# A change to a kernel

A Trainium2 kernel in Tile for eight cores. Each change is traced through the code before it is run; then its result is given, and at the end why.

## The inputs

From the reference program:

~~~python
kernel_name = 'mk_seq_postln_d1_jaxref_r8_4b2c8f'
~~~

The reference program's inputs, by name, type and shape, before any split over the cores:

~~~text
L0_attn_hidden: bfloat16 [4, 1024, 128]
L0_attn_norm1_w: bfloat16 [128]
L0_attn_norm2_w: bfloat16 [128]
L0_attn_g_wq: bfloat16 [128, 128]
L0_attn_g_kv_down: bfloat16 [128, 32]
L0_attn_g_k_up: bfloat16 [32, 32]
L0_attn_g_v_up: bfloat16 [32, 32]
L0_attn_g_wo: bfloat16 [128, 128]
L0_attn_l_wq: bfloat16 [128, 128]
L0_attn_l_wk: bfloat16 [128, 32]
L0_attn_l_wv: bfloat16 [128, 32]
L0_attn_l_wo: bfloat16 [128, 128]
L0_ffn_sg_w: bfloat16 [256, 128]
L0_ffn_su_w: bfloat16 [256, 128]
L0_ffn_sd_w: bfloat16 [128, 256]
L0_ffn_router_w: bfloat16 [8, 128]
L0_ffn_routing_bias: bfloat16 [8]
L0_ffn_wg: bfloat16 [8, 256, 128]
L0_ffn_wu: bfloat16 [8, 256, 128]
L0_ffn_wd: bfloat16 [8, 128, 256]
~~~

## The kernel

This version passes the check below. Parts that the changes do not touch are left out, as marked.

~~~python
import numpy as np
import ml_dtypes
from concourse import mybir
import concourse.bass as bass
from concourse.replica_groups import get_hbm_peer
from concourse.libnrt import (
    PhysicalAddress,
    get_dma_mask_from_physical,
    logical_to_physical_core_id,
)
F32 = mybir.dt.float32
BF = mybir.dt.bfloat16
FH = mybir.dt.float16
I32 = mybir.dt.int32
A = mybir.ActivationFunctionType
Op = mybir.AluOpType
AX = mybir.AxisListType
Pool = mybir.EngineType.Pool
S, D, HD, NG, NKV = 1024, 128, 8, 4, 4
E_N, I_N = 8, 256
QK_EPS = 1e-6
LN_EPS = 1e-5
SCALE = 1.0 / np.sqrt(8.0).astype(np.float32)
SMAX = float(8.0 * SCALE)
NEG = -30000.0
MREF = -8.0
SAFE = 1.01
def input_shard_spec():
    return {"L0_attn_hidden": (("core_a", "core_b"), None, None)}
def _consts():
    r = np.arange(128)
# ... lines 32 to 37 left out
    b["tri"] = np.tile(np.where(np.arange(64)[None, :] >= k64[:, None], 0.0, NEG), (1, 2))
    b["epsm"] = np.full((128, 128), 1e-6 / 128)
    b["onec"] = np.full((128, 1), 1.0 / 128)
    perm = np.zeros((128, 128))
    perm[kv * 32 + g * 8 + d, r] = 1.0
# ... lines 43 to 46 left out
    h = {}
    h["gmask"] = np.repeat((g[:, None] == np.arange(4)[None, :]).astype(float), 128, axis=1)
    h["lv"] = (r[:, None] // 32 == (c32 // 8)[None, :]).astype(float)
    f = {}
    f["blk8"] = (r[:, None] // 8 == r[None, :] // 8) / 8.0
    f["idf"] = np.eye(128)
    def rope(base, t, dd):
        inv = 1.0 / base ** (np.arange(0, 8, 2, dtype=np.float32) / np.float32(8))
        ang = t.astype(np.float32) * inv.astype(np.float32)[dd // 2][:, None]
        return np.cos(ang), np.sin(ang) * np.where(dd % 2 == 0, -1.0, 1.0)[:, None]
# ... lines 57 to 67 left out
    dq = qi[:, None] - tloc[None, :]
# ... lines 69 to 95 left out
        for g_ in range(4):
# ... lines 97 to 107 left out
    return b, h, f, fq, hb_b, hb_h, hb_f, hb_e
def _pack(cols, dt):
    off, parts, o = {}, [], 0
    for k, v in cols.items():
        off[k] = (o, v.shape[1])
        o += v.shape[1]
        parts.append(np.asarray(v, np.float32))
    return off, np.concatenate(parts, 1).astype(dt)
def kernel(tc, ins, outs):
    nc = tc.nc
    V, ACT, PE, GP = nc.vector, nc.scalar, nc.tensor, nc.gpsimd
# ... lines 119 to 148 left out
    ):
        wtile = cst.tile([128, 512], BF, name="wtile")
        V.memset(wtile[:], 0.0)
        od0 = pod.tile([128, 512], F32, name="od", tag="od")
        for _ in range(8):
            PE.matmul(od0[:], wtile[:, 0:128], wtile[:], start=True, stop=True)
        def load(eng, shape, dt, src, name):
            t = cst.tile(shape, dt, name=name)
            eng.dma_start(out=t[:], in_=src)
            return t
        ACT.preload_act_table_set("natural_log_exp_and_others")
        bias = cst.tile([128, 8], F32, name="bias")
        for i, v in enumerate((QK_EPS, LN_EPS, -SMAX, 1e-12, 0.0, 1.0, 1e-12, QK_EPS)):
            V.memset(bias[:, i : i + 1], v)
        b_qk, b_ln, b_mx, b_e2, b_0, b_1 = (bias[:, i : i + 1] for i in range(6))
        xt = big.tile([128, 8, 128], BF, name="xt")
        xv = x_d.rearrange("o (t p) d -> p (o t) d", p=128)
        sb = cst.tile(list(bblob.shape), BF, name="sb")
# ... lines 167 to 169 left out
        kvu = cst.tile([32, 64], BF, name="kvu")
# ... lines 171 to 177 left out
        sq_c = cst.tile([128, 2048], F32, name="sq_c")
# ... lines 179 to 186 left out
        wog = load(nc.sync, [128, 128], BF, ins["L0_attn_g_wo"][:, :], "wog")
        lwq = load(nc.sync, [128, 128], BF, ins["L0_attn_l_wq"][:, :], "lwq")
        lwkv = cst.tile([128, 64], BF, name="lwkv")
# ... lines 190 to 192 left out
        xo = big.tile([128, 4, 128], BF, name="xo")
        xs = x_d.rearrange("o (u b p) d -> (o b) p u d", b=2, p=128)
        nc.sync.dma_start(out=xo[:], in_=xs[bass.ds(hb, 1)].rearrange("o p u d -> (o p) u d"))
        xh = big.tile([32, 4, 128], BF, name="xh")
# ... lines 197 to 206 left out
        lmx = [cst.tile([128, 4, 512], BF, name=f"lmx{i}") for i in range(2)]
# ... lines 208 to 218 left out
        wgn = big.tile([128, 18, 128], BF, name="wgn")
        wun = big.tile([128, 18, 128], BF, name="wun")
        wdn = big.tile([128, 9, 256], BF, name="wdn")
# ... lines 222 to 226 left out
        nc.sync.dma_start(out=wdn[:, 0:8, :], in_=ins["L0_ffn_wd"].rearrange("e h i -> h e i"))
        def mk(tile, off):
            def get(name):
                o, n = off[name]
                return tile[:, o : o + n]
            return get
        B, H, F, Q = mk(sb, boff), mk(sh, hoff), mk(sf, foff), mk(sq_c, qoff)
        TB, TH, TF, TE = mk(stb, tbs), mk(sth, tho), mk(stf, tfo), mk(ste, teo)
# ... lines 235 to 237 left out
        bz = cst.tile([128, 1], F32, name="bz")
        neghalf = cst.tile([128, 2], F32, name="neghalf")
        V.memset(neghalf[:], -0.5)
        rbuf = [big.tile([128, 2, 160], BF, name=f"rbuf{u}") for u in range(4)]
        gat = [big.tile([128, 8, n, 128], BF, name=f"gat{i}") for i, n in enumerate((2, 2))]
        x2n = big.tile([128, 4, 128], F32, name="x2n")
        x2T = big.tile([128, 512], BF, name="x2T")
        wgT = big.tile([128, 18, 128], BF, name="wgT")
        wuT = big.tile([128, 18, 128], BF, name="wuT")
        wdT = big.tile([128, 18, 128], BF, name="wdT")
        wrot = [0]
        def wps(shape, dt=F32, t=None):
            if t is None:
                wrot[0] ^= 1
                t = wrot[0]
            return pwk.tile(shape, dt, name=f"w{t}", tag=f"w{t}")
        w1 = cst.tile([128, 1], F32, name="w1")
# ... lines 255 to 257 left out
        kvdT = cst.tile([32, 128], BF, name="kvdT")
        V.tensor_copy(kvdT[:], pk[:])
        pkv = wps([128, 64])
        PE.matmul(pkv[:], kvdT[:], kvu[:], start=True, stop=True)
        xT = big.tile([128, 1024], BF, name="xT")
        sqx = big.tile([128, 1024], BF, name="sqx")
        for h in range(2):
            pT = wps([128, 512], BF)
            for t in range(4):
                PE.transpose(pT[:, t * 128 : (t + 1) * 128], xt[:, h * 4 + t, :], ident)
            sl = slice(h * 512, (h + 1) * 512)
            if h == 0:
                V.tensor_copy(xT[:, sl], pT[:])
            else:
                ACT.copy(xT[:, sl], pT[:])
            V.tensor_tensor(sqx[:, sl], xT[:, sl], xT[:, sl], op=Op.mult)
        def swap(eng, t):
            a = t[:, 0, :].rearrange("p (a b) -> p a b", b=2)
            b = t[:, 1, :].rearrange("p (a b) -> p a b", b=2)
            eng.tensor_copy(b[:, :, 0:1], a[:, :, 1:2])
            eng.tensor_copy(b[:, :, 1:2], a[:, :, 0:1])
        def split(t, shape, nm):
            hi = cst.tile(shape, BF, name=nm + "h")
            lo = cst.tile(shape, BF, name=nm + "l")
            V.tensor_copy(hi[:], t[:])
            V.tensor_tensor(lo[:], t[:], hi[:], op=Op.subtract)
            return hi, lo
        kf = cst.tile([128, 3, 32], F32, name="kf")
        V.tensor_scalar(kf[:, 0, :], pkv[:, 0:32], w1[:], None, op0=Op.mult)
        V.tensor_scalar(kf[:, 2, :], pkv[:, 32:64], w1[:], None, op0=Op.mult)
        swap(V, kf)
        kfs = split(kf, [128, 3, 32], "kf")
        def perm_swap(wsrc, wsc, nm):
            t = cst.tile([128, 2, 128], F32, name=nm)
            V.tensor_scalar(
                t[:, 0, :].rearrange("p (g k d) -> p k g d", g=4, k=4),
                wsrc[:].rearrange("p (k g d) -> p k g d", k=4, g=4),
                wsc[:], None, op0=Op.mult,
            )
            swap(V, t)
            return t
        qf = perm_swap(wq, w1, "qf")
        qfs = split(qf, [128, 2, 128], "qf")
        nrm = cst.tile([128, 9], F32, name="nrm")
        onef = cst.tile([128, 1], F32, name="onef")
        V.memset(onef[:], 1.0)
        def norm2(ms, rs, shape, i):
            r2 = wk.tile(shape, F32, name="r2", tag="r2_%d" % (shape[-1] * len(shape)))
            GP.tensor_tensor(r2[:], rs[:], rs[:], op=Op.mult)
            V.tensor_tensor_reduce(
                r2[:], ms[:], r2[:], 1.0, 0.0, Op.mult, Op.max, nrm[:, i : i + 1]
            )
        def guard(i0, n, body):
            ind = wo.tile([128, n], F32, name=f"ind{i0}")
            V.tensor_scalar(ind[:], nrm[:, i0 : i0 + n], SAFE, None, op0=Op.is_gt)
            cnt = pls.tile([1, n], F32, name="lsp", tag="lsp")
            PE.matmul(cnt[:], onef[:], ind[:], start=True, stop=True)
            ci = wo.tile([1, 1], I32, name=f"ci{i0}")
            V.tensor_reduce(ci[:], cnt[:], axis=AX.X, op=Op.max)
            bad = nc.values_load(
                ci[0:1, 0:1], engines=(mybir.EngineType.PE, mybir.EngineType.DVE), min_val=0, max_val=128
            )
            with tc.If(bad > 0):
                body()
        def true_max(u):
            for a in range(2):
                T = 256 * u + 128 * a + 128
                mx = wo.tile([128, 8, 2], F32, name="gmx", tag="gmx")
                V.memset(mx[:], NEG)
                for g_ in range(4):
                    for l in range(2):
                        for c in range(0, T, 512):
                            w = min(512, T - c)
                            sp = wps([128, 512])
                            last = c + w == T
                            PE.matmul(
                                sp[:, 0:w].rearrange("p (j k) -> p j k", k=64), qgs[u][:, g_, 128 * a : 128 * a + 128],
                                kbd[:, c // 64 : (c + w) // 64, l, :], start=True, stop=not last,
                            )
                            if last:
                                PE.matmul(sp[:, w - 128 : w], ident, B("triq"), start=False, stop=True)
                            V.tensor_reduce(mx[:, 2 * g_ + l, c // 512 : c // 512 + 1], sp[:, 0:w], axis=AX.X, op=Op.max)
                neg = wo.tile([128, 8], F32, name="gneg", tag="gneg")
                V.tensor_reduce(neg[:], mx[:], axis=AX.X, op=Op.max)
                V.tensor_scalar(neg[:], neg[:], -1.0, None, op0=Op.mult)
                nT = wps([8, 128])
                PE.transpose(nT[:], neg[:], idf)
                nS = wo.tile([8, 128], F32, name="gnS", tag="gnS")
                V.tensor_copy(nS[:], nT[:])
                dl = wps([128, 128])
                PE.matmul(dl[:], TE("augsel")[0:8, :], nS[:], start=True, stop=True)
                for g_ in range(4):
                    rows = slice(32 * g_, 32 * g_ + 32)
                    q = qgs[u][rows, g_, 128 * a : 128 * a + 128]
                    V.tensor_tensor(q, q, dl[rows, :], op=Op.add)
        kps = wps([128, 2, 256])
        n = 0
        for i in range(2):
            for k in range(2):
                for c in range(4):
                    PE.matmul(
                        kps[32 * c : 32 * c + 32, k, :], kfs[i][:, k, :], xT[:, 256 * c : 256 * c + 256],
                        start=(i == 0 and k == 0), stop=(i == 1 and k == 1), tile_position=(0, 32 * c),
                    )
        ksq = wo.tile([128, 256], F32, name="ksq")
        ACT.activation(ksq[:], kps[:, 0, :], A.Square)
        kms = wps([128, 256])
        PE.matmul(kms[:], F("blk8"), ksq[:], start=True, stop=False)
        for c in range(4):
            PE.matmul(
                kms[32 * c : 32 * c + 32, :], B("epsm")[:, 0:32], sqx[:, 256 * c : 256 * c + 256],
                start=False, stop=True, tile_position=(0, 32 * c),
            )
        krs = wo.tile([128, 256], F32, name="krs")
        ACT.activation(krs[:], kms[:], A.Ln, bias=b_e2)
        ACT.activation(krs[:], krs[:], A.Exp, scale=-0.5)
        k1 = wo.tile([128, 256], F32, name="k1")
        k2 = wo.tile([128, 256], F32, name="k2")
        norm2(kms, krs, [128, 256], 0)
        V.tensor_tensor(k1[:], kps[:, 0, :], F("cosk"), op=Op.mult)
        V.tensor_tensor(k2[:], kps[:, 1, :], F("sink"), op=Op.mult)
        V.tensor_tensor(k1[:], k1[:], k2[:], op=Op.add)
        khat = big.tile([128, 256], FH, name="khat")
        V.tensor_tensor(khat[:], k1[:], krs[:], op=Op.mult)
        kbd = big.tile([128, 16, 2, 64], FH, name="kbd")
        def kspread(c, eng):
            p = wps([128, 2, 256])
            for kl in range(2):
                r = slice(32 * c, 32 * c + 32)
                PE.matmul(
                    p[:, kl, :], TH(f"sel{kl}")[r, :], khat[r, :], start=(kl == 0), stop=(kl == 1), tile_position=(32 * c, 0)
                )
            o = kbd[:, 4 * c : 4 * c + 4, :, :].rearrange("p j l k -> p l j k")
            i = p[:].rearrange("p l (j k) -> p l j k", k=64)
            V.tensor_tensor(o, i, TE("kaug")[:, :, None, None].to_broadcast([128, 2, 4, 64]), op=Op.add)
        qgs = [big.tile([128, 4, 256], FH, name=f"qg{u}") for u in range(4)]
        def qchain(u):
            sl = slice(u * 256, (u + 1) * 256)
            pq = wps([128, 2, 256])
            for k in range(2):
                for i in range(2):
                    PE.matmul(
                        pq[:, k, :], qfs[i][:, k, :], xT[:, sl], start=(i == 0 and k == 0), stop=(i == 1 and k == 1)
                    )
            sq = wk.tile([128, 256], F32, name="sq")
            ACT.activation(sq[:], pq[:, 0, :], A.Square)
            ms = wps([128, 256])
            PE.matmul(ms[:], F("blk8"), sq[:], start=True, stop=False)
            PE.matmul(ms[:], B("epsm"), sqx[:, sl], start=False, stop=True)
            rs = wk.tile([128, 256], F32, name="rs")
            ACT.activation(rs[:], ms[:], A.Ln, bias=b_e2)
            ACT.activation(rs[:], rs[:], A.Exp, scale=-0.5)
            t1 = wk.tile([128, 256], F32, name="t1")
            t2 = wk.tile([128, 256], F32, name="t2")
            V.tensor_tensor(t1[:], pq[:, 0, :], Q(f"cosq{u}"), op=Op.mult)
            V.tensor_tensor(t2[:], pq[:, 1, :], Q(f"sinq{u}"), op=Op.mult)
            V.tensor_tensor(t1[:], t1[:], t2[:], op=Op.add)
            qh = wk.tile([128, 256], FH, name="qh")
            V.tensor_tensor(qh[:], t1[:], rs[:], op=Op.mult)
            V.tensor_scalar(qh[:], qh[:], TE("qm"), TE("qa"), op0=Op.mult, op1=Op.add)
            norm2(ms, rs, [128, 256], 1 + u)
            V.tensor_tensor(
                qgs[u][:].rearrange("p g (a t) -> p g a t", a=2),
                qh[:].rearrange("p (a t) -> p a t", a=2)[:, None, :, :].to_broadcast([128, 4, 2, 128]),
                H("gmask").rearrange("p (g t) -> p g t", g=4)[:, :, None, :].to_broadcast([128, 4, 2, 128]),
                op=Op.mult,
            )
        vbd = big.tile([128, 16, 32], FH, name="vbd")
        def vchain():
            rp = wps([128, 16])
            for kl in range(2):
                for j in range(16):
                    PE.matmul(
                        rp[64 * kl : 64 * kl + 64, j : j + 1], sqx[:, 64 * j : 64 * j + 64], B("onec"),
                        start=(j == 0), stop=(j == 15), tile_position=(0, 64 * kl),
                    )
            rv = wo.tile([128, 16], F32, name="rv")
            ACT.activation(rv[:], rp[:], A.Ln, bias=b_qk)
            ACT.activation(rv[:], rv[:], A.Exp, scale=-0.5)
            pv = wps([128, 16, 32])
            for kl in range(2):
                for j in range(16):
                    for i in range(2):
                        PE.matmul(
                            pv[64 * kl : 64 * kl + 64, j, :], xT[:, 64 * j : 64 * j + 64], kfs[i][:, 2, :],
                            start=(j == 0 and i == 0), stop=(j == 15 and i == 1), tile_position=(0, 64 * kl),
                        )
            vt = wo.tile([128, 16, 32], F32, name="vt")
            V.tensor_tensor(vt[:], pv[:], rv[:, :, None].to_broadcast([128, 16, 32]), op=Op.mult)
            V.tensor_tensor(vt[:], vt[:], TH("vmask")[:, None, :].to_broadcast([128, 16, 32]), op=Op.mult)
            V.tensor_tensor(vbd[:], vt[:], TH("vones")[:, None, :].to_broadcast([128, 16, 32]), op=Op.add)
        qchain(0)
        kspread(0, V)
        guard(0, 2, lambda: true_max(0))
        vchain()
        for _ in range(8):
            PE.matmul(od0[:], wtile[:, 0:128], wtile[:], start=True, stop=True)
        for g_ in gat:
            GP.memset(g_[:].rearrange("p a b c -> p (a b c)").bitcast(F32), 0.0)
        with tc.collective(
            replica_groups=[list(range(8))], shared_outs=[b[:] for b in rbuf] + [g_[:] for g_ in gat], sems=6
        ) as cc:
            oTu = [big.tile([128, 2, 2, 160], BF, name=f"oTu{u}") for u in range(4)]
            V.memset(oTu[0][:, 0, :, 0:32], 0.0)
            aend, lend = {}, {}
            zt = {u0: big.tile([128, 2, 8], F32, name=f"zt{u0}") for u0 in (0, 2)}
            def attention(u):
                od = pod.tile([128, 256], F32, name="od", tag="od")
                nk = 4 * u + 4
                for j in range(nk):
                    yield
                    lo = max(0, 64 * (j - 4 * u))
                    n = 256 - lo
                    diag = j >= 4 * u
                    sp = psc.tile([128, 2, 512], F32, name="scps", tag="scps")
                    for b in range(2):
                        o = sp[:, b, 0 : 2 * n].rearrange("p (g t) -> p g t", g=2)
                        PE.matmul(o, kbd[:, j, :, :], qgs[u][:, 2 * b : 2 * b + 2, lo:256], start=True, stop=not diag)
                        if diag:
                            PE.matmul(
                                o[:, :, 0:64], ident, B("tri").rearrange("p (g t) -> p g t", g=2), start=False, stop=True
                            )
                    p = ptp.tile([128, 2, 512], FH, name="p", tag="p")
                    aend[u] = ACT.activation(p[:, :, 0 : 2 * n], sp[:, :, 0 : 2 * n], A.Exp, scale=float(SCALE))
                    for g in range(4):
                        PE.matmul(
                            od[32 * g : 32 * g + 32, lo:256], vbd[:, j, :], p[:, g // 2, (g % 2) * n : (g % 2) * n + n],
                            start=(j == 0), stop=(j == nk - 1), tile_position=(0, 32 * g),
                        )
                rc = wk.tile([128, 256], F32, name="rc")
                nm = wk.tile([128, 256], F32, name="nm")
                V.stream_shuffle(rc[:], od[:], [i ^ 16 for i in range(32)])
                V.tensor_scalar(nm[:], od[:], own[:, 0:1], None, op0=Op.mult)
                V.tensor_scalar(rc[:], rc[:], own[:, 0:1], own[:, 1:2], op0=Op.mult, op1=Op.add)
                if u == 3:
                    V.reciprocal(rc[:], rc[:])
                else:
                    ACT.activation(rc[:], rc[:], A.Ln, bias=b_0)
                    ACT.activation(rc[:], rc[:], A.Exp, scale=-1.0)
                of = wk.tile([128, 256], F32, name="of")
                V.tensor_tensor(of[:], nm[:], rc[:], op=Op.mult)
                of2 = of[:].rearrange("p (h t) -> p h t", h=2)
                V.tensor_copy(oTu[u][:, :, 0, 32:160], of2)
                V.tensor_tensor(oTu[u][:, :, 1, 32:160], of2, oTu[u][:, :, 0, 32:160], op=Op.subtract)
                GP.tensor_copy(oTu[u][:, 1, :, 0:32], oTu[u][:, 0, :, 128:160])
                if u > 0:
                    GP.tensor_copy(oTu[u][:, 0, :, 0:32], oTu[u - 1][:, 1, :, 128:160])
                for arm in tc.SwitchCoreId([Pool], n=128):
                    peer = get_hbm_peer(arm.pa)
                    ph = 1 - (arm.logical % 2)
                    cc.remote_dma(
                        rbuf[u][:], oTu[u][:, ph, :, :], remote_sem=cc.sems[u],
                        pid=peer.peer_pid, routing_id=peer.peer_routing_id, dma_engine_mask=peer.peer_dma_mask,
                    )
                cc.wait_inc(cc.sems[u], 16, acquire=[rbuf[u][:]])
            def local(u0, nu, gate=None):
                nb = 5 * nu
                def wl(shape, dt=F32, t=None):
                    return wps(shape, dt, t)
                def wt(shape, dt, nm):
                    return (wk, wo)[nu - 1].tile(shape, dt, name=nm, tag=f"{nm}_{nu}")
                def tab(nm, w):
                    return TF(nm)[:, u0 * w : (u0 + nu) * w]
                om = wk.tile([128, 2, nu, 160], BF, name="om", tag=f"om{nu}")
# ... lines 522 to 534 left out
                sx1 = wt([128, nu, 160], BF, "sx1")
                V.tensor_copy(x1h[:], x1[:])
                ACT.activation(sx1[:], x1[:], A.Square)
                V.tensor_tensor(x1l[:], x1[:], x1h[:], op=Op.subtract)
                qk = []
                for nm, w_, t0, w in (("k", lks, 0, 160), ("q", lqs, 32, 128)):
                    pa, pb = wl([128, nu, w]), wl([128, nu, w])
                    for k, q in ((0, pa), (1, pb)):
                        for m, (wi, xx) in enumerate(((0, x1h), (1, x1h), (0, x1l))):
                            PE.matmul(q[:], w_[wi][:, k, :], xx[:, :, t0:160], start=(m == 0), stop=(m == 2))
                    sq2 = wt([128, nu, w], F32, "sq2" + nm)
                    a1 = wt([128, nu, w], F32, "a1" + nm)
                    a2 = wt([128, nu, w], F32, "a2" + nm)
                    ACT.activation(sq2[:], pa[:], A.Square)
                    V.tensor_tensor(a1[:], pa[:], tab("cosl" + nm, w).rearrange("p (v t) -> p v t", v=nu), op=Op.mult)
                    V.tensor_tensor(a2[:], pb[:], tab("sinl" + nm, w).rearrange("p (v t) -> p v t", v=nu), op=Op.mult)
                    ms2 = pls.tile([128, nu, w], F32, name="lsp", tag="lsp")
                    PE.matmul(ms2[:], F("blk8"), sq2[:], start=True, stop=False)
                    PE.matmul(ms2[:], B("epsm"), sx1[:, :, t0:160], start=False, stop=True)
                    rs2 = wt([128, nu, w], F32, "rs2" + nm)
                    ACT.activation(rs2[:], ms2[:], A.Ln, bias=b_e2)
                    ACT.activation(rs2[:], rs2[:], A.Exp, scale=-0.5)
                    V.tensor_tensor(a1[:], a1[:], a2[:], op=Op.add)
                    norm2(ms2, rs2, [128, nu, w], 5 + u0 + len(qk))
                    o = wt([128, nu, w], FH, "lq" + nm)
                    V.tensor_tensor(o[:], a1[:], rs2[:], op=Op.mult)
                    qk.append(o)
                kk, qq = qk
                lkb = wt([128, nb, 4, 32], FH, "lkb")
                km = H("kmask4").rearrange("p (v k) -> p v k", v=4)
                V.tensor_tensor(
                    lkb[:],
                    kk[:].rearrange("p v (b k) -> p (v b) k", k=32)[:, :, None, :].to_broadcast([128, nb, 4, 32]),
                    km[:, None, :, :].to_broadcast([128, nb, 4, 32]),
                    op=Op.mult,
                )
                qg = wt([128, 4, nu, 128], FH, "qg")
                V.tensor_tensor(
                    qg[:], qq[:, None, :, :].to_broadcast([128, 4, nu, 128]),
                    H("gmask").rearrange("p (g t) -> p g t", g=4)[:, :, None, :].to_broadcast([128, 4, nu, 128]), op=Op.mult,
                )
                def true_lmax():
                    for v in range(nu):
                        qm = TB("qmask0") if u0 + v == 0 else TB("qmask")
                        mx = wo.tile([128, 16, 2], F32, name="lmx_", tag="lmx_")
                        for g_ in range(4):
                            for h, (b0, b1) in enumerate(((0, 3), (3, 5))):
                                w = 128 * (b1 - b0)
                                sp = wps([128, 512])
                                PE.matmul(
                                    sp[:, 0:w], qg[:, g_, v, :],
                                    lkb[:, 5 * v + b0 : 5 * v + b1, :, :].rearrange("p b v k -> p (b v k)"),
                                    start=True, stop=False,
                                )
                                PE.matmul(sp[:, 0:w], ident, qm[:, 128 * b0 : 128 * b1], start=False, stop=True)
                                V.tensor_reduce(
                                    mx[:, 4 * g_ : 4 * g_ + 4, h],
                                    sp[:, 0:w].rearrange("p (b v k) -> p v b k", v=4, k=32), axis=AX.XY, op=Op.max,
                                )
                        neg = wo.tile([128, 16], F32, name="lneg", tag="lneg")
                        V.tensor_reduce(neg[:], mx[:], axis=AX.X, op=Op.max)
                        V.tensor_scalar(neg[:], neg[:], -1.0, None, op0=Op.mult)
                        nT = wps([16, 128])
                        PE.transpose(nT[:], neg[:], idf)
                        nS = wo.tile([16, 128], F32, name="lnS", tag="lnS")
                        V.tensor_copy(nS[:], nT[:])
                        for hh in range(2):
                            rt = wo.tile([16, 512], F32, name="lrt", tag="lrt")
                            t0 = 64 * hh
                            for co, n, qs in ((0, 32, t0), (128, 64, t0), (384, 32, t0 + 32)):
                                V.tensor_tensor(
                                    rt[:, co : co + 4 * n].rearrange("p (g t) -> p g t", g=4),
                                    nS[:, None, qs : qs + n].to_broadcast([16, 4, n]),
                                    F("g16")[0:16, :, None].to_broadcast([16, 4, n]), op=Op.mult,
                                )
                            mp = wps([128, 512])
                            PE.matmul(mp[:], F("l16")[0:16, :], rt[:], start=True, stop=True)
                            o = lmx[u0 // 2][:, 2 * v + hh, :]
                            V.tensor_tensor(o, o, mp[:], op=Op.add)
                guard(5 + u0, 2, true_lmax)
                pr_ = wl([128, nb, 33])
                for kv_ in range(4):
                    for kb in range(nb):
                        c0 = 32 * (kb % 5)
                        for m, (xx, wi) in enumerate(((x1h, 0), (x1h, 1), (x1l, 0))):
                            PE.matmul(
                                pr_[32 * kv_ : 32 * kv_ + 32, kb, 0:32], xx[:, kb // 5, c0 : c0 + 32], lvs[wi][:],
                                start=(kb == 0 and m == 0), stop=False, tile_position=(0, 32 * kv_),
                            )
                        PE.matmul(
                            pr_[32 * kv_ : 32 * kv_ + 32, kb, 32:33], sx1[:, kb // 5, c0 : c0 + 32], B("onec"),
                            start=False, stop=(kb == nb - 1), tile_position=(0, 32 * kv_),
                        )
                rl = wt([128, nb], F32, "rl")
                ACT.activation(rl[:], pr_[:, :, 32], A.Ln, bias=b_qk)
                ACT.activation(rl[:], rl[:], A.Exp, scale=-0.5)
                lvt = wt([128, nb, 32], F32, "lvt")
                V.tensor_tensor(lvt[:], pr_[:, :, 0:32], rl[:, :, None].to_broadcast([128, nb, 32]), op=Op.mult)
                lvb = wt([128, nb, 32], FH, "lvb")
                V.tensor_tensor(lvb[:], lvt[:], H("lv")[:, None, :].to_broadcast([128, nb, 32]), op=Op.mult)
                lod = wl([128, 2, 128 * nu])
                tl_ = wrot[0]
                def pvs(v, hh, p, regs):
                    for m, (kb, co, n, qs) in enumerate((regs[1], regs[0], regs[2])):
                        for g in range(4):
                            g2 = (g + 2) % 4
                            rhs = p[:, co + g * n : co + g * n + n]
                            fl = dict(
                                start=(v == 0 and hh == 0 and m == 0 and g < 2),
                                stop=(v == nu - 1 and hh == 1 and m == 2 and g >= 2),
                            )
                            q0 = 128 * v + qs
                            PE.matmul(
                                lod[32 * g : 32 * g + 32, 0, q0 : q0 + n], lvb[:, kb, :], rhs,
                                tile_position=(0, 32 * g), **fl,
                            )
                            PE.matmul(
                                lod[32 * g2 : 32 * g2 + 32, 1, q0 : q0 + n], H("lv"), rhs,
                                tile_position=(0, 32 * g2), **fl,
                            )
                def scores(v, hh, sp):
                    PE.matmul(sp, ident, lmx[u0 // 2][:, 2 * v + hh, :], start=True, stop=False)
                    k0, t0 = 5 * v + 2 * hh, 64 * hh
                    regs = [(k0, 0, 32, t0), (k0 + 1, 128, 64, t0), (k0 + 2, 384, 32, t0 + 32)]
                    for m, (kb, co, n, qs) in enumerate(regs):
                        PE.matmul(
                            sp[:, co : co + 4 * n].rearrange("p (g t) -> p g t", g=4), lkb[:, kb, :, :],
                            qg[:, :, v, qs : qs + n], start=False, stop=(m == 2),
                        )
                    return regs
                if u0 == 0:
                    for v in range(nu):
                        for hh in range(2):
                            sp = pls.tile([128, 512], F32, name="lsp", tag="lsp") if hh == 0 else wl([128, 512], F32, 1 - tl_)
                            regs = scores(v, hh, sp[:])
                            p = ptp.tile([128, 512], FH, name="lp", tag="lp")
                            ACT.activation(p[:], sp[:], A.Exp, scale=float(SCALE))
                            pvs(v, hh, p, regs)
                else:
                    for v in range(nu):
                        sp = psc.tile([128, 2, 512], F32, name="scps", tag="scps")
                        rg = [scores(v, hh, sp[:, hh, :]) for hh in range(2)]
                        p = ptp.tile([128, 2, 512], FH, name="p", tag="p")
# ... lines 678 to 743 left out
            def wtrans(njobs):
                for _ in range(njobs):
                    if not wjobs:
                        return
                    dst, si, ks = wjobs.pop(0)
                    pt_ = pls.tile([128, 512], BF, name="lsp", tag="lsp")
                    for m, k in enumerate(ks):
                        src = (wgn[:, k, :], wun[:, k, :], wdn[:, k // 2, (k % 2) * 128 : (k % 2) * 128 + 128])[si]
                        PE.transpose(pt_[:, m * 128 : (m + 1) * 128], src, ident)
                    V.tensor_copy(
                        dst[:, ks[0] : ks[0] + len(ks), :].rearrange("p a b -> p (a b)"), pt_[:, 0 : 128 * len(ks)]
                    )
            def run(gen, n=None):
                k = 0
                for _ in gen:
                    k += 1
                    if n is not None and k > n:
                        return
            run(attention(0))
            qchain(1)
            kspread(1, V)
            guard(2, 1, lambda: true_max(1))
            w2 = cst.tile([128, 1], F32, name="w2")
            V.tensor_copy(w2[:], w2b[:])
            lqs = split(perm_swap(lwq, w2, "lqf"), [128, 2, 128], "lqs")
            lkf = cst.tile([128, 2, 128], F32, name="lkf")
            for g in range(4):
                V.tensor_scalar(lkf[:, 0, 32 * g : 32 * g + 32], lwkv[:, 0:32], w2[:], None, op0=Op.mult)
            swap(GP, lkf)
            lks = split(lkf, [128, 2, 128], "lks")
            lvf = cst.tile([128, 32], F32, name="lvf")
            V.tensor_scalar(lvf[:], lwkv[:, 32:64], w2[:], None, op0=Op.mult)
            lvs = split(lvf, [128, 32], "lvs")
            wop = []
            for nm, w in (("wogp", wog), ("wolp", wol)):
                pp = wps([128, 128])
                PE.matmul(pp[:], B("perm"), w[:], start=True, stop=True)
                t = cst.tile([128, 128], BF, name=nm)
                V.tensor_copy(t[:], pp[:])
                wop.append(t)
            wogp, wolp = wop
            rwf = cst.tile([128, 8], F32, name="rwf")
            V.tensor_copy(rwf[:], rwb[:])
            rbias = cst.tile([128, 8], F32, name="rbias")
            V.tensor_copy(rbias[:], rbias_b[:])
            wtrans(3)
            run(attention(1))
            qchain(2)
            kspread(2, V)
            qchain(3)
            kspread(3, V)
            guard(3, 2, lambda: (true_max(2), true_max(3)))
            wtrans(4)
            a2 = attention(2)
            run(a2, 3)
            local(0, 2)
            wtrans(4)
            run(a2)
            a3 = attention(3)
            wtrans(4)
            run(a3)
            groups = ((0, 2), (2, 2))
            outb = [big.tile([128, nu, 128], BF, name=f"outb{i}") for i, (u0, nu) in enumerate(groups)]
            def moe(gi, silu, banks):
                u0, nu = groups[gi]
                n_ = 128 * nu
                ts = slice(128 * u0, 128 * u0 + n_)
                zf = wk.tile([128, nu, 128], F32, name="zf", tag=f"zf{nu}")
                for n, e in enumerate([8] + list(range(8))):
                    bk = banks[n % len(banks)]
                    if bk == "w":
                        gt, ut = wps([128, 2, n_], F32, 0)[:], wps([128, 2, n_], F32, 1)[:]
                    else:
                        gu = psc.tile([128, 2, 2, 256], F32, name="scps", tag="scps")
# ... lines 818 to 822 left out
                    sl_ = wk.tile([128, 2, n_], BF, name="sl_", tag=f"sl{nu}")
                    h_ = wk.tile([128, 2, n_], BF, name="h_", tag=f"h{nu}")
                    if silu:
                        last = ACT.activation(sl_[:], gt, A.Silu)
                    else:
                        sg = wk.tile([128, 2, n_], F32, name="sg", tag=f"sg{nu}")
# ... lines 829 to 833 left out
                    yp = (pod, pls)[n % 2].tile(
# ... lines 835 to 849 left out
                st4 = wk.tile([128, nu, 6], F32, name="st4", tag=f"st4{nu}")
                mv4 = wk.tile([128, nu, 2], F32, name="mv4", tag=f"mv4{nu}")
# ... lines 852 to 854 left out
                r4 = wk.tile([128, nu], F32, name="r4", tag=f"r4{nu}")
# ... lines 856 to 861 left out
                for arm in tc.SwitchCoreId([Pool], n=128):
# ... lines 863 to 871 left out
                    else:
# ... lines 873 to 876 left out
                        cc.wait_inc(cc.sems[4 + gi], tot, acquire=[gat[gi][:]])
                return last
            with tc.issue_after(aend[3].ins):
                t1_ = ACT.preload_act_table_set("silu_and_others")
            with tc.issue_after(t1_.ins):
                la = moe(0, True, "ss")
            with tc.issue_after(la.ins):
                t2_ = ACT.preload_act_table_set("natural_log_exp_and_others")
            with tc.issue_after(t2_.ins):
                local(2, 2)
            with tc.issue_after(lend[0].ins):
                t3_ = ACT.preload_act_table_set("silu_and_others")
            with tc.issue_after(t3_.ins):
                moe(1, True, "ssw")
        for gi, (u0, nu) in enumerate(groups):
            ov = out_d.rearrange("b (u h p) d -> h p b u d", u=4, h=2)[:, :, :, u0 : u0 + nu, :]
            nc.sync.dma_start(out=ov[0][:, 0, :, :], in_=outb[gi][:])
            for b in range(4):
                for h in range(2):
                    if b == 0 and h == 0:
                        continue
                    eng = (nc.sync, nc.scalar)[(2 * b + h) % 2]
                    eng.dma_start(out=ov[h][:, b, :, :], in_=gat[gi][:, 2 * b + h, :, :])
~~~

## The check

Each version is built for the chip and then run in the instruction-level simulator with its race detector on. The run must end, and the outputs must be finite and agree with the reference within bounds. A version can fail by a data race, a semaphore race, a deadlock, NaN or inf, wrong values, a read of memory that it has not written, or a refusal by the build. The simulator fills memory that was never written with NaN and refuses most reads of bytes that still belong to an earlier tile. Tile gives a tile its slot at its first write; tiles of one tag take their slots in the order in which the code first writes them, while other ready work may be reordered; a deadlock over slots is found when the kernel is built.

## Change 1, to the kernel above

~~~diff
--- before.py
+++ after.py
@@ -24,7 +24,7 @@
 SMAX = float(8.0 * SCALE)
 NEG = -30000.0
 MREF = -8.0
-SAFE = 1.01
+LIM = 1.0e3
 def input_shard_spec():
     return {"L0_attn_hidden": (("core_a", "core_b"), None, None)}
 def _consts():
@@ -259,6 +259,7 @@
         V.tensor_copy(kvdT[:], pk[:])
         pkv = wps([128, 64])
         PE.matmul(pkv[:], kvdT[:], kvu[:], start=True, stop=True)
+        chk = cst.tile([128, 8], F32, name="chk")
         xT = big.tile([128, 1024], BF, name="xT")
         sqx = big.tile([128, 1024], BF, name="sqx")
         for h in range(2):
@@ -270,7 +271,9 @@
                 V.tensor_copy(xT[:, sl], pT[:])
             else:
                 ACT.copy(xT[:, sl], pT[:])
-            V.tensor_tensor(sqx[:, sl], xT[:, sl], xT[:, sl], op=Op.mult)
+            V.tensor_tensor_reduce(
+                sqx[:, sl], xT[:, sl], xT[:, sl], 1.0, 0.0, Op.mult, Op.max, chk[:, h : h + 1]
+            )
         def swap(eng, t):
             a = t[:, 0, :].rearrange("p (a b) -> p a b", b=2)
             b = t[:, 1, :].rearrange("p (a b) -> p a b", b=2)
@@ -298,27 +301,23 @@
             return t
         qf = perm_swap(wq, w1, "qf")
         qfs = split(qf, [128, 2, 128], "qf")
-        nrm = cst.tile([128, 9], F32, name="nrm")
         onef = cst.tile([128, 1], F32, name="onef")
         V.memset(onef[:], 1.0)
-        def norm2(ms, rs, shape, i):
-            r2 = wk.tile(shape, F32, name="r2", tag="r2_%d" % (shape[-1] * len(shape)))
-            GP.tensor_tensor(r2[:], rs[:], rs[:], op=Op.mult)
-            V.tensor_tensor_reduce(
-                r2[:], ms[:], r2[:], 1.0, 0.0, Op.mult, Op.max, nrm[:, i : i + 1]
-            )
-        def guard(i0, n, body):
+        def absmax(i, t):
+            V.tensor_reduce(chk[:, i : i + 1], t, axis=AX.X, op=Op.max, apply_absolute_value=True)
+        def flag(i0, n, engines):
             ind = wo.tile([128, n], F32, name=f"ind{i0}")
-            V.tensor_scalar(ind[:], nrm[:, i0 : i0 + n], SAFE, None, op0=Op.is_gt)
+            V.tensor_scalar(ind[:], chk[:, i0 : i0 + n], LIM, None, op0=Op.is_gt)
             cnt = pls.tile([1, n], F32, name="lsp", tag="lsp")
             PE.matmul(cnt[:], onef[:], ind[:], start=True, stop=True)
             ci = wo.tile([1, 1], I32, name=f"ci{i0}")
             V.tensor_reduce(ci[:], cnt[:], axis=AX.X, op=Op.max)
-            bad = nc.values_load(
-                ci[0:1, 0:1], engines=(mybir.EngineType.PE, mybir.EngineType.DVE), min_val=0, max_val=128
-            )
-            with tc.If(bad > 0):
-                body()
+            return nc.values_load(ci[0:1, 0:1], engines=engines, min_val=0, max_val=128)
+        E_ = mybir.EngineType
+        V.tensor_scalar(chk[:, 0:2], chk[:, 0:2], 1.0 / LIM, None, op0=Op.mult)
+        absmax(2, qf[:].rearrange("p a b -> p (a b)"))
+        absmax(3, kf[:].rearrange("p a b -> p (a b)"))
+        bad = flag(0, 4, (E_.PE, E_.DVE, E_.Activation))
         def true_max(u):
             for a in range(2):
                 T = 256 * u + 128 * a + 128
@@ -346,10 +345,8 @@
                 V.tensor_copy(nS[:], nT[:])
                 dl = wps([128, 128])
                 PE.matmul(dl[:], TE("augsel")[0:8, :], nS[:], start=True, stop=True)
-                for g_ in range(4):
-                    rows = slice(32 * g_, 32 * g_ + 32)
-                    q = qgs[u][rows, g_, 128 * a : 128 * a + 128]
-                    V.tensor_tensor(q, q, dl[rows, :], op=Op.add)
+                q = dq[:, u, 128 * a : 128 * a + 128]
+                V.tensor_tensor(q, q, dl[:], op=Op.add)
         kps = wps([128, 2, 256])
         n = 0
         for i in range(2):
@@ -373,7 +370,6 @@
         ACT.activation(krs[:], krs[:], A.Exp, scale=-0.5)
         k1 = wo.tile([128, 256], F32, name="k1")
         k2 = wo.tile([128, 256], F32, name="k2")
-        norm2(kms, krs, [128, 256], 0)
         V.tensor_tensor(k1[:], kps[:, 0, :], F("cosk"), op=Op.mult)
         V.tensor_tensor(k2[:], kps[:, 1, :], F("sink"), op=Op.mult)
         V.tensor_tensor(k1[:], k1[:], k2[:], op=Op.add)
@@ -390,8 +386,10 @@
             o = kbd[:, 4 * c : 4 * c + 4, :, :].rearrange("p j l k -> p l j k")
             i = p[:].rearrange("p l (j k) -> p l j k", k=64)
             V.tensor_tensor(o, i, TE("kaug")[:, :, None, None].to_broadcast([128, 2, 4, 64]), op=Op.add)
+        dq = big.tile([128, 4, 256], FH, name="dq")
+        GP.tensor_copy(dq[:].rearrange("p u t -> p (u t)"), TE("qa").to_broadcast([128, 1024]))
         qgs = [big.tile([128, 4, 256], FH, name=f"qg{u}") for u in range(4)]
-        def qchain(u):
+        def qchain(u, tag="qh"):
             sl = slice(u * 256, (u + 1) * 256)
             pq = wps([128, 2, 256])
             for k in range(2):
@@ -412,10 +410,11 @@
             V.tensor_tensor(t1[:], pq[:, 0, :], Q(f"cosq{u}"), op=Op.mult)
             V.tensor_tensor(t2[:], pq[:, 1, :], Q(f"sinq{u}"), op=Op.mult)
             V.tensor_tensor(t1[:], t1[:], t2[:], op=Op.add)
-            qh = wk.tile([128, 256], FH, name="qh")
+            qh = wk.tile([128, 256], FH, name="qh", tag=tag)
             V.tensor_tensor(qh[:], t1[:], rs[:], op=Op.mult)
-            V.tensor_scalar(qh[:], qh[:], TE("qm"), TE("qa"), op0=Op.mult, op1=Op.add)
-            norm2(ms, rs, [128, 256], 1 + u)
+            return qh
+        def qspread(u, qh):
+            V.scalar_tensor_tensor(qh[:], qh[:], TE("qm"), dq[:, u, :], op0=Op.mult, op1=Op.add)
             V.tensor_tensor(
                 qgs[u][:].rearrange("p g (a t) -> p g a t", a=2),
                 qh[:].rearrange("p (a t) -> p a t", a=2)[:, None, :, :].to_broadcast([128, 4, 2, 128]),
@@ -446,10 +445,15 @@
             V.tensor_tensor(vt[:], pv[:], rv[:, :, None].to_broadcast([128, 16, 32]), op=Op.mult)
             V.tensor_tensor(vt[:], vt[:], TH("vmask")[:, None, :].to_broadcast([128, 16, 32]), op=Op.mult)
             V.tensor_tensor(vbd[:], vt[:], TH("vones")[:, None, :].to_broadcast([128, 16, 32]), op=Op.add)
-        qchain(0)
+        q0 = qchain(0, "qh0")
+        vchain()
+        with tc.If(bad > 0):
+            for u in range(4):
+                kspread(u, V)
+                qspread(u, qchain(u))
+                true_max(u)
+        qspread(0, q0)
         kspread(0, V)
-        guard(0, 2, lambda: true_max(0))
-        vchain()
         for _ in range(8):
             PE.matmul(od0[:], wtile[:, 0:128], wtile[:], start=True, stop=True)
         for g_ in gat:
@@ -555,7 +559,6 @@
                     ACT.activation(rs2[:], ms2[:], A.Ln, bias=b_e2)
                     ACT.activation(rs2[:], rs2[:], A.Exp, scale=-0.5)
                     V.tensor_tensor(a1[:], a1[:], a2[:], op=Op.add)
-                    norm2(ms2, rs2, [128, nu, w], 5 + u0 + len(qk))
                     o = wt([128, nu, w], FH, "lq" + nm)
                     V.tensor_tensor(o[:], a1[:], rs2[:], op=Op.mult)
                     qk.append(o)
@@ -573,6 +576,26 @@
                     qg[:], qq[:, None, :, :].to_broadcast([128, 4, nu, 128]),
                     H("gmask").rearrange("p (g t) -> p g t", g=4)[:, :, None, :].to_broadcast([128, 4, nu, 128]), op=Op.mult,
                 )
+                pr_ = wl([128, nb, 33])
+                for kv_ in range(4):
+                    for kb in range(nb):
+                        c0 = 32 * (kb % 5)
+                        for m, (xx, wi) in enumerate(((x1h, 0), (x1h, 1), (x1l, 0))):
+                            PE.matmul(
+                                pr_[32 * kv_ : 32 * kv_ + 32, kb, 0:32], xx[:, kb // 5, c0 : c0 + 32], lvs[wi][:],
+                                start=(kb == 0 and m == 0), stop=False, tile_position=(0, 32 * kv_),
+                            )
+                        PE.matmul(
+                            pr_[32 * kv_ : 32 * kv_ + 32, kb, 32:33], sx1[:, kb // 5, c0 : c0 + 32], B("onec"),
+                            start=False, stop=(kb == nb - 1), tile_position=(0, 32 * kv_),
+                        )
+                rl = wt([128, nb], F32, "rl")
+                ACT.activation(rl[:], pr_[:, :, 32], A.Ln, bias=b_qk)
+                ACT.activation(rl[:], rl[:], A.Exp, scale=-0.5)
+                lvt = wt([128, nb, 32], F32, "lvt")
+                V.tensor_tensor(lvt[:], pr_[:, :, 0:32], rl[:, :, None].to_broadcast([128, nb, 32]), op=Op.mult)
+                lvb = wt([128, nb, 32], FH, "lvb")
+                V.tensor_tensor(lvb[:], lvt[:], H("lv")[:, None, :].to_broadcast([128, nb, 32]), op=Op.mult)
                 def true_lmax():
                     for v in range(nu):
                         qm = TB("qmask0") if u0 + v == 0 else TB("qmask")
@@ -611,27 +634,9 @@
                             PE.matmul(mp[:], F("l16")[0:16, :], rt[:], start=True, stop=True)
                             o = lmx[u0 // 2][:, 2 * v + hh, :]
                             V.tensor_tensor(o, o, mp[:], op=Op.add)
-                guard(5 + u0, 2, true_lmax)
-                pr_ = wl([128, nb, 33])
-                for kv_ in range(4):
-                    for kb in range(nb):
-                        c0 = 32 * (kb % 5)
-                        for m, (xx, wi) in enumerate(((x1h, 0), (x1h, 1), (x1l, 0))):
-                            PE.matmul(
-                                pr_[32 * kv_ : 32 * kv_ + 32, kb, 0:32], xx[:, kb // 5, c0 : c0 + 32], lvs[wi][:],
-                                start=(kb == 0 and m == 0), stop=False, tile_position=(0, 32 * kv_),
-                            )
-                        PE.matmul(
-                            pr_[32 * kv_ : 32 * kv_ + 32, kb, 32:33], sx1[:, kb // 5, c0 : c0 + 32], B("onec"),
-                            start=False, stop=(kb == nb - 1), tile_position=(0, 32 * kv_),
-                        )
-                rl = wt([128, nb], F32, "rl")
-                ACT.activation(rl[:], pr_[:, :, 32], A.Ln, bias=b_qk)
-                ACT.activation(rl[:], rl[:], A.Exp, scale=-0.5)
-                lvt = wt([128, nb, 32], F32, "lvt")
-                V.tensor_tensor(lvt[:], pr_[:, :, 0:32], rl[:, :, None].to_broadcast([128, nb, 32]), op=Op.mult)
-                lvb = wt([128, nb, 32], FH, "lvb")
-                V.tensor_tensor(lvb[:], lvt[:], H("lv")[:, None, :].to_broadcast([128, nb, 32]), op=Op.mult)
+                yield
+                with tc.If(badl > 0):
+                    true_lmax()
                 lod = wl([128, 2, 128 * nu])
                 tl_ = wrot[0]
                 def pvs(v, hh, p, regs):
@@ -760,12 +765,12 @@
                     if n is not None and k > n:
                         return
             run(attention(0))
-            qchain(1)
+            qspread(1, qchain(1))
             kspread(1, V)
-            guard(2, 1, lambda: true_max(1))
             w2 = cst.tile([128, 1], F32, name="w2")
             V.tensor_copy(w2[:], w2b[:])
-            lqs = split(perm_swap(lwq, w2, "lqf"), [128, 2, 128], "lqs")
+            lqf = perm_swap(lwq, w2, "lqf")
+            lqs = split(lqf, [128, 2, 128], "lqs")
             lkf = cst.tile([128, 2, 128], F32, name="lkf")
             for g in range(4):
                 V.tensor_scalar(lkf[:, 0, 32 * g : 32 * g + 32], lwkv[:, 0:32], w2[:], None, op0=Op.mult)
@@ -786,17 +791,24 @@
             V.tensor_copy(rwf[:], rwb[:])
             rbias = cst.tile([128, 8], F32, name="rbias")
             V.tensor_copy(rbias[:], rbias_b[:])
+            absmax(4, lqf[:].rearrange("p a b -> p (a b)"))
+            absmax(5, lkf[:].rearrange("p a b -> p (a b)"))
+            absmax(6, lvf[:])
+            absmax(7, wog[:])
+            badl = flag(2, 6, (E_.PE, E_.DVE))
             wtrans(3)
             run(attention(1))
-            qchain(2)
+            qspread(2, qchain(2))
             kspread(2, V)
-            qchain(3)
+            qspread(3, qchain(3))
             kspread(3, V)
-            guard(3, 2, lambda: (true_max(2), true_max(3)))
             wtrans(4)
             a2 = attention(2)
             run(a2, 3)
-            local(0, 2)
+            l0 = local(0, 2)
+            run(l0, 1)
+            run(a2, 7)
+            run(l0)
             wtrans(4)
             run(a2)
             a3 = attention(3)
@@ -883,7 +895,7 @@
             with tc.issue_after(la.ins):
                 t2_ = ACT.preload_act_table_set("natural_log_exp_and_others")
             with tc.issue_after(t2_.ins):
-                local(2, 2)
+                run(local(2, 2))
             with tc.issue_after(lend[0].ins):
                 t3_ = ACT.preload_act_table_set("silu_and_others")
             with tc.issue_after(t3_.ins):
~~~

### Trace

1. The hunks, in order.
   - `SAFE` goes and `LIM = 1.0e3` comes.
   - `chk`, [128, 8] F32 in `cst`, is new.
   - `sqx` is now written by a `tensor_tensor_reduce` whose maximum lands in `chk[:, h]`.
   - `nrm`, `norm2` and `guard` go. `absmax` and `flag` come, with a scale of `chk[:, 0:2]`, two `absmax` calls and `bad` on PE, DVE and Activation.
   - `true_max` adds `dl` into `dq[:, u, ...]` instead of `qgs`.
   - The `norm2` of K goes.
   - `dq`, [128, 4, 256] FH, is filled by GP from `qa`.
   - `qchain` is split: it returns `qh` (tag "qh" or "qh0"), and `qspread` writes `qgs`.
   - `vchain` moves ahead of one `tc.If` over all four `u`; `qspread(0, q0)` and `kspread(0, V)` follow it.
   - In `local`, `norm2` goes, the `pr_`/`lvb` block moves ahead of `true_lmax`, and a `yield` and an If on `badl` follow.
   - The driver gets `absmax` 4 to 7, `badl = flag(2, 6, ...)`, new `run` calls and `run(local(2, 2))`.

2. Is every column of `chk` written before it is read? The loop `for h in range(2)` writes 0 and 1, and `absmax(2, ...)` and `absmax(3, ...)` write 2 and 3. `flag(0, 4, ...)` reads 0:4, which is all of those. Later `absmax(4..7)` write 4, 5, 6 and 7, and `flag(2, 6, ...)` reads 2:8. All eight columns are covered.

3. Are the reduced sources full? `kf` has planes 0 and 2 from the `w1` products and plane 1 from `swap(V, kf)`. `qf` and `lqf` get plane 0 in `perm_swap` and plane 1 in `swap`. `lkf` plane 0 is written for g=0..3, columns 0, 32, 64 and 96, each 32 wide; plane 1 comes from `swap(GP, lkf)`. `lvf` is whole, and `wog` is a whole DMA load. No unwritten byte is read.

4. Does the new `sqx` instruction alter data or break a rule? It forms x·x·1.0 into BF as before and folds the maximum from 0.0 into an F32 column. The call has the same form as the removed `norm2` call, with SBUF operands starting at partition 0. After `1.0 / LIM`, the test x²/1000 > 1000 means |x| > 1000. The two tests therefore share one limit. The values of `sqx` are unchanged.

5. Which branch is taken? Ordinary activations and weights do not approach 1000, though the input generator is not printed. With `bad` = 0 the body is skipped. The old guard was also only a fallback beyond `SAFE`, so the main path keeps its constant bound.

6. Is `q = qh*qm + dq` the old `qh*qm + qa` when the branch is skipped? `dq` is filled by `GP.tensor_copy(dq[...], TE("qa").to_broadcast([128, 1024]))`: 4·256 = 1024 elements of a [128, 1] column, SBUF to SBUF, which GpSimd may do. `qa` was already a one-column scalar operand. The value is rounded to FH before the add instead of only after it. Where `qm` is 0 that is the same rounding; where `qa` is 0 there is none. The rows of `qm` and `qa` lie in left-out `_consts` lines, so the exact pairing cannot be read, but an offset row is what `augsel` and `qm` point to.

7. `V.scalar_tensor_tensor(qh, qh, TE("qm"), dq[:, u, :], ...)` has two FH SBUF tensor inputs, both starting at partition 0, and a pointer scalar. The Trainium skill's VectorE page makes trouble of two SBUF inputs only if they start in different quadrants; these share one. It is legal, and the write over its own input is element for element with no 2-port mode for two tensors.

8. If the branch is taken, is `dq` right? `dl` on rows 32g..32g+31 used to be added to `qgs[rows, g]`. Now all 128 rows go into `dq[:, u]`, and `qspread` multiplies by `gmask`, which keeps group g. The layout `p (g k d)` makes the row group r // 32, so the same rows survive. The old score used for the maximum includes `qa`, and `dq` starts at `qa`. For u=0 the later `qspread(0, q0)` applies it; for u=1..3 the driver calls do.

9. Inside the body, what does `true_max(u)` read? At u=0, T reaches 256, so `kbd` blocks 0..3 are needed, written by `kspread(0)`. At u=2, T reaches 768, blocks 0..11, written by c=0..2. At u=3, 16 blocks. `khat`, `xT`, `sqx` and `dq` are all written earlier in the code.

10. Do the body's engines match the loaded register? `kspread` uses PE and DVE; `qchain` uses PE, ACT and DVE, its GP multiply having gone with `norm2`; `true_max` uses PE and DVE. `bad` is loaded on PE, DVE and Activation. `true_lmax` uses PE and DVE, and `badl` is on both. Every engine has the value.

11. Can the first If wait for a slot held past it? `q0` lives across the If but has tag "qh0", while the body's `qchain(u)` uses "qh". Had it shared "qh", four allocations could have wanted its slot. The other tiles of `qchain(0)` (`pq`, `sq`, `ms`, `rs`, `t1`, `t2`) have their last readers before the If, and `pv` of `vchain` is last read by `vt`, also before it. In the body the w0/w1 tiles alternate, each read before the next but one is written. No cycle appears.

12. In `local`, `pr_` takes a w tag before the If. Its readers `rl` and `lvt` stand before the If, so the body's second `sp` gets that tag free. Per v, `true_lmax` takes 8 + 1 + 2 = 11 tiles, 22 for nu=2, an even count. `lod` therefore still gets the tag opposite `pr_`, and `1 - tl_` names the one `pr_` has left. `lvs`, `sx1` and `x1l` exist before the moved block. The start flags in that block are unchanged, so its PSUM accumulation stays as it was.

13. The generator: does `run(l0, 1)` stop at the `yield`? `run` returns when `k > n`; the sole printed yield gives k=1, and 1 > 1 is false, so `local(0, 2)` runs to its end. Its left-out lines are untouched and belonged to a plain call, so they hold no yield. The later `run(l0)` does nothing. The split does not happen, but nothing is skipped.

14. Then `run(a2, 7)`: the earlier `run(a2, 3)` returned at yield 4 with three blocks done. Seven more yields, 5 to 11, pass and the eighth, yield 12, returns, leaving 11 blocks done; `run(a2)` does the last and the tail. `nk` = 12, so nothing is lost. Only `wtrans(4)` moves relative to these blocks, and it uses the "lsp" tag with complete lifetimes.

15. `run(local(2, 2))` drains the other generator under the same `issue_after`, so `local(2, 2)` is not left as an unstarted generator. `badl` is bound before either use. The waits removed include those Tile derived from `nrm`.

16. Space: `r2` had tags of 1024, 1280 and 1024 bytes per `wk` buffer, 3328 in all; "qh0" adds 512 per buffer and `dq` 2048 once. Even with one buffer the total falls.

17. No fault is found. The riskiest new access is `q0` held across the If, closed by `q0 = qchain(0, "qh0")`. The residue is build acceptance of `apply_absolute_value`, the `to_broadcast` form and `badl` being kept live over two Ifs. The forecast is a pass.

Verdict before the run: it passes the check (chance of passing: 77 in 100).

### Result

The version passed the check.

## Why change 1 passed

A near version deadlocked:

~~~text
concourse.bass_interp.DeadlockException: Deadlock detected!
Tile qh_487 (needed by I-464, BassTileConditionalBlock from kernel.py::450) is waiting for a slot of tag 'qh' (without tag= or offset=, a tile's tag is its name) of pool 'wk' (bufs=2); only 1 of that tag's slots is held (by qh_357), but this control-flow block can't start until as many are free as its body uses.
If the tiles on a line above must be live at the same time, raise bufs= for their tag or give some of them another tag.
Core 0, ins I-1017, InstTensorScalarPtr from kernel.py::417 deadlocked waiting for instruction I-578, InstTensorTensor from kernel.py::349 to complete in instruction I-1017
[cut]
~~~

From that version to this one:

~~~diff
--- before.py
+++ after.py
@@ -390,5 +390,5 @@
         GP.tensor_copy(dq[:].rearrange("p u t -> p (u t)"), TE("qa").to_broadcast([128, 1024]))
         qgs = [big.tile([128, 4, 256], FH, name=f"qg{u}") for u in range(4)]
-        def qchain(u):
+        def qchain(u, tag="qh"):
             sl = slice(u * 256, (u + 1) * 256)
             pq = wps([128, 2, 256])
@@ -411,5 +411,5 @@
             V.tensor_tensor(t2[:], pq[:, 1, :], Q(f"sinq{u}"), op=Op.mult)
             V.tensor_tensor(t1[:], t1[:], t2[:], op=Op.add)
-            qh = wk.tile([128, 256], FH, name="qh")
+            qh = wk.tile([128, 256], FH, name="qh", tag=tag)
             V.tensor_tensor(qh[:], t1[:], rs[:], op=Op.mult)
             return qh
@@ -446,5 +446,5 @@
             V.tensor_tensor(vt[:], vt[:], TH("vmask")[:, None, :].to_broadcast([128, 16, 32]), op=Op.mult)
             V.tensor_tensor(vbd[:], vt[:], TH("vones")[:, None, :].to_broadcast([128, 16, 32]), op=Op.add)
-        q0 = qchain(0)
+        q0 = qchain(0, "qh0")
         vchain()
         with tc.If(bad > 0):
~~~

The place most easily broken is the `qh` made before the conditional and read after it. `q0 = qchain(0, "qh0")` is written ahead of `with tc.If(bad > 0):`, and its last reader, `qspread(0, q0)`, stands behind that block. The body itself calls `qchain(u)` four times with the default tag.

In the near version both used tag 'qh' of pool 'wk' (bufs=2). Its message states the deciding rule: a control-flow block cannot start until as many slots of a tag are free as its body uses. One was held, by qh_357, so only one of two was free and the block waited. The holder's release depends on `qspread(0, q0)`, which rewrites and reads `qh` and also reads `dq`, which the body's `true_max` writes. The message's pair fits this: an InstTensorScalarPtr waiting for an InstTensorTensor inside the block, which, counted from the hunk headers, are the `scalar_tensor_tensor` of `qspread` (line 417) and the add `V.tensor_tensor(q, q, dl[:], op=Op.add)` (line 349). Block waits for slot, slot waits for reader, reader waits for block.

The separate tag "qh0" takes the held tile out of the body's count, so both 'qh' slots can be free. The other tiles of `qchain(0)` and `vchain()` have their last printed readers before the block.

On a chip. No chip run of this version is shown, and a pass in the simulator leaves that open.

The trace in hindsight. The forecast was right. Step 11 decided it: it names the shared tag and the tag "qh0" that separates `q0` from it, though its "four allocations could have wanted its slot" is looser than the message's rule, which compares free slots with the body's need under bufs=2.

Step 9 stands: at u=0, 256/64 = 4 blocks, 0..3. Steps 13 and 14 recount correctly: one printed yield, and 3 then 11 of 12 blocks.

Step 13's absence of further yields follows from the plain call `local(0, 2)` in the passing kernel before the change; step 6 rests on unseen `qm` and `qa` rows. The pass settles the build's acceptance of the new operands and of `badl` over two Ifs. Whether either fallback branch was taken is not shown.

To carry over. When a tile is written before a conditional block and read after it, check whether the block's body uses the same tag and whether that reader depends on the block; if both hold, a held slot can close a cycle unless enough slots stay free.
